# A change to a kernel

A Trainium2 kernel in raw Bass. Each change is traced through the code before it is run; then its result is given, and at the end why.

## The inputs

The reference program's inputs, by name, type and shape:

~~~text
x: float32 [8, 256, 128]
cond_1024: float32 [8, 128]
mask_BxS_ik0: int32 [8, 256]
L0_cond_norm_w: float32 [128]
L0_cond_scale_w: float32 [128, 128]
L0_cond_scale_b: float32 [128]
L0_cond_shift_w: float32 [128, 128]
L0_cond_shift_b: float32 [128]
L0_cond_qkv_w: float32 [384, 128]
L0_cond_proj_w: float32 [128, 128]
L0_cond_proj_b: float32 [128]
L0_cond_mlp_w1: float32 [1024, 128]
L0_cond_mlp_b1: float32 [1024]
L0_cond_mlp_w2: float32 [128, 512]
L0_cond_mlp_b2: float32 [128]
~~~

## The kernel

This version passes the check below. Parts that the changes do not touch are left out, as marked.

~~~python
from contextlib import ExitStack
import concourse.bass as bass
from concourse import mybir
F32 = mybir.dt.float32
F32R = mybir.dt.float32r
BF16 = mybir.dt.bfloat16
I32 = mybir.dt.int32
U32 = mybir.dt.uint32
ALU = mybir.AluOpType
ACT = mybir.ActivationFunctionType
AX = mybir.AxisListType
C = 128
B, N = 8, 256
TOK = B * N
H, D = 16, 8
MLP = 4 * C
G = H // 2
CH = 512
NC = TOK // CH
BC = CH // N
KT = N // 128
WARM = (8, 2)
VW = D + 1
EPS = 1e-6
MASKED = -float(2 ** 100)
ONES_BF16 = 0x3F803F80
Q_PARTS = [0, 0, 0, 1, 1, 2]
K_PARTS = [0, 1, 2, 0, 1, 0]
SLOTS = len(Q_PARTS)
PITCH = 8
HEAD_ROWS = D * PITCH
ROW_MASK = 55
ROW_MAX = 62
STACK_DMAS = 2 * SLOTS + 1
FIRST_DMAS = SLOTS + 1
HALVES = 2 * B
UNITS = B * G
PIECES = [(0, 1), (1, 1), (2, 2), (4, 2), (6, 2)]
NP = len(PIECES)
PART_BUFFERS = [0, 0, 1, 2, 0]
QK_BANKS = [(5, 6), (1, 2), (5, 6), (5, 6), (5, 6)]
TINY = float(2 ** -63)
PRE_SQUARE = (-1, -1, -1, 0, 2)
PRE_Q = (-1, -1, 1, 4, 6)
PRE_K = (-1, -1, 2, 5, 7)
PRE_V = (-1, -1, 3, 5, 7)
PRE_NORM = (-1, -1, -1, 0, 3)
PRE_REST_Q = (-1, -1, 2, 5, 7)
PRE_REST_K = (-1, -1, 3, 5, 7)
MT = MLP // C
LEAD = 8
P_LN_SUM, P_INVERSE_SUM, P_OVER_SUM, P_PROJECT, P_SQUARE, P_MEAN, P_LN_NORM, P_INVERSE_NORM, P_NORM, P_SHIFT, \
    P_SECOND_PART = (7, 8, 9, 10, 12, 13, 15, 16, 17, 19, 22)
RING = 3
LAG = 2
AT_INVERSE_SUM, AT_OVER_SUM, AT_PROJECT, AT_RESIDUAL, AT_SQUARE, AT_MEAN, AT_GUARD, AT_INVERSE_NORM, AT_NORM, \
    AT_SHIFT, AT_SECOND_PART = (3, 3, 5, 5, 6, 7, 7, 8, 8, 9, 9)
OUT_LAG = 3
SPLIT_PAIRS = NC * MLP // C - 2
GB = OUT_LAG + 1
V_NORM, V_SCALE_B, V_SHIFT_B, V_PROJ_B, V_B2, V_B1 = 0, 1, 2, 3, 4, 5
NVEC = V_B1 + 2 * MLP // C
def turn_position(k):
    return 4 * k + 4
def project_position(c):
    return BC * G * (c + 1) + LEAD + P_PROJECT
def square_position(c):
    return BC * G * (c + 1) + LEAD + P_MEAN
# ... lines 69 to 77 left out
ITEMS = ring_items()
SLOTS_MLP = list(range(AT_PROJECT + 1)) + ["project"] + list(range(AT_PROJECT + 1, AT_MEAN + 1)) + ["square"] + \
    list(range(AT_MEAN + 1, NC * MT))
def piece_columns(e):
    first, count = PIECES[e]
    return first // BC, slice(first % BC * N, (first % BC + count) * N)
def batches_until(e):
    return PIECES[e][0] + PIECES[e][1]
def piece_of(b):
    return b if b < BC else b // BC + 1
def item(*what):
    return ITEMS.index(what)
def build(nc, x_t, small, mask, front_w, back_w, out_t):
    o_rows = nc.dram_tensor("o_rows", [B, H, 32, N], F32).ap()
    ctx = ExitStack()
    with ctx:
        def sb(name, shape, dt=F32):
            return ctx.enter_context(nc.sbuf_tensor(name, shape, dt))
        def sem(name):
            return ctx.enter_context(nc.semaphore(name))
# ... lines 98 to 106 left out
        ones = sb("ones", [B, C])
# ... lines 108 to 111 left out
        words = sb("words", [C, 3])
# ... lines 113 to 117 left out
        any_valid = sb("any_valid", [B, 1])
        any_diag = sb("any_diag", [B, B])
        mask_add = sb("mask_add", [B, N], BF16)
        any_scale = sb("any_scale", [C, B])
        sq = sb("sq", [C, 2, CH])
        rs = sb("rs", [C, NC, CH])
        xn = sb("xn", [C, 2, CH])
        h = sb("h", [C, 2, CH])
        o_den = sb("o_den", [C, NC, CH])
        rest = sb("rest", [C, 2, 2, CH])
        parts = sb("parts", [C, 3, 2, 3, CH], BF16)
# ... lines 129 to 144 left out
        h2_lo = sb("h2_lo", [C, G // 2, CH], F32R)
        w_parts = sb("w_parts", [C, 6, CH], F32R)
        with ExitStack() as stacks:
            k_stack = stacks.enter_context(nc.sbuf_tensor("k_stack", [C, 2, G, CH], BF16))
            q_stack = stacks.enter_context(nc.sbuf_tensor("q_stack", [C, 2, G, CH], BF16))
        gated_hi = sb("gated_hi", [C, G // 2, CH], F32R)
        gated_lo = sb("gated_lo", [C, G // 2, CH], F32R)
        bank = ctx.enter_context(nc.psum_tensor("bank", [C, 8, CH], F32))
# ... lines 153 to 155 left out
        s_wa = sem("s_wa")
        s_wb = sem("s_wb")
        s_const = sem("s_const")
        s_fill_k = sem("s_fill_k")
        s_fill_q = [sem(f"s_fill_q{c}") for c in range(2)]
        s_words = sem("s_words")
        s_sig = sem("s_sig")
        s_cond = sem("s_cond")
        s_small = sem("s_small")
        s_gain = sem("s_gain")
        s_shift = sem("s_shift")
        s_any = sem("s_any")
# ... lines 168 to 175 left out
        s_qk = sem("s_qk")
        s_v = sem("s_v")
        s_part0 = [sem("s_part0_q"), sem("s_part0_k")]
        s_rest = [sem("s_rest_q"), sem("s_rest_k")]
        s_v_out = sem("s_v_out")
        s_split = [sem("s_split_q"), sem("s_split_k")]
        s_last = [sem("s_last_q"), sem("s_last_k")]
        s_ones = [sem(f"s_ones{i}") for i in range(2)]
        s_stack = [sem(f"s_stack{b}") for b in range(B)]
        s_first_k = [sem(f"s_first_k{b}") for b in range(BC)]
        s_a = sem("s_a")
        s_ad = sem("s_ad")
        s_mp = sem("s_mp")
        s_mr = [sem(f"s_mr{i}") for i in range(2)]
        s_b = sem("s_b")
        s_e = sem("s_e")
# ... lines 192 to 214 left out
        def words_of(rows):
            return rows.bitcast(F32).rearrange("p (s t) -> p s t", t=CH)
        block = ctx.enter_context(nc.Block())
        @block.sync
        def _(sp):
# ... lines 220 to 229 left out
            sp.dma_start(back[:, :], back_w).then_inc(s_wb, 16)
            def ones_rows(i):
                sp.wait_ge(s_fill_q[i], 1)
                sp.dma_start(q_stack[ROW_MASK:C:HEAD_ROWS, i, :, :],
                             ones_row[:, :].unsqueeze(1).to_broadcast([1, 2 * G, CH])).then_inc(s_ones[i], 16)
            def old_stack_read(b):
                if b >= 2 * BC:
                    sp.wait_ge(s_b, 2 * G * (b - 2 * BC + 1))
            def mask_rows(b):
                c, at = b // BC, b % BC * N
                if b % BC == 0 and c < 2:
                    sp.wait_ge(s_fill_k, c + 1)
                sp.dma_start(k_stack[ROW_MASK:C:HEAD_ROWS, c % 2, :, at:at + N],
                             mask_add[b:b + 1, :].unsqueeze(1).to_broadcast([1, 2 * G, N])).then_inc(s_stack[b], 16)
            def part_rows(b, j, stack, side, slots):
                c, at, e = b // BC, b % BC * N, piece_of(b)
                for slot in range(SLOTS):
                    if slots[slot] == j:
                        sp.dma_start(stack[slot:C:PITCH, c % 2, :, at:at + N],
                                     parts[:, PART_BUFFERS[e], side, j, at:at + N]).then_inc(s_stack[b], 16)
            def first_stacks(b):
                for j in range(3):
                    sp.wait_ge((s_part0, s_split, s_last)[j][0], b + 1)
                    part_rows(b, j, q_stack, 0, Q_PARTS)
            def stacks_of(b):
                e = piece_of(b)
                old_stack_read(b)
                mask_rows(b)
                for j in range(3):
                    sp.wait_ge((s_part0, s_split, s_last)[j][0], e + 1)
                    part_rows(b, j, q_stack, 0, Q_PARTS)
                    sp.wait_ge((s_part0, s_split, s_last)[j][1], e + 1)
                    part_rows(b, j, k_stack, 1, K_PARTS)
            def store_outputs(k):
                b, half = divmod(k, 2)
                sp.wait_ge(s_od, k + 1)
                dst = o_rows[b, 8 * half:8 * half + 8, :, :].rearrange("(q j) r t -> (j r) q t", j=4)
                sp.dma_start(dst, o_sb[:, k % 2, :].rearrange("r (q t) -> r q t", q=2)).then_inc(s_ow[k % 2], 16)
            def load_outputs(b):
                for i in range(2):
                    sp.wait_ge(s_ow[i], 16 * (b + 1))
                c, at = divmod(b, BC)
                sp.dma_start(o_num[:, c, at * N:(at + 1) * N], o_rows[b, :, 0:D, :]).then_inc(s_or[c], 16)
                sp.dma_start(o_den[:, c, at * N:(at + 1) * N],
                             o_rows[b, :, D:D + 1, :].to_broadcast([H, D, N])).then_inc(s_or[c], 16)
            sp.wait_ge(s_const, 7)
            ones_rows(0)
            sp.wait_ge(s_mask, 5)
            mask_rows(0)
            mask_rows(1)
            first_stacks(0)
            first_stacks(1)
            ones_rows(1)
            stacks_of(2)
            stacks_of(3)
            for k in range(HALVES):
                store_outputs(k)
                if k % 2:
                    load_outputs(k // 2)
                if k % 2 == 0 and k // 2 + 2 * BC < B:
                    stacks_of(k // 2 + 2 * BC)
            for b in range(B):
                c, at = b // BC, (b % BC) * N
                sp.wait_ge(s_out, b + 1)
                sp.dma_start(out_t[:, b * N:(b + 1) * N], out_sb[:, c, at:at + N]).then_inc(s_store, 16)
            sp.wait_ge(s_store, 16 * B)
        @block.gpsimd
        def _(pool):
# ... lines 298 to 309 left out
            def second_part(e, i):
                c, at = piece_columns(e)
                pool.wait_ge(s_rest[i], e + 1)
                nc.gpsimd.tensor_copy(parts[:, PART_BUFFERS[e], i, 1, at], rest[:, c % 2, i, at]).then_inc(s_split[i], 1)
            def third_part(e, i):
                c, at = piece_columns(e)
                pool.wait_ge(s_split[i], e + 1)
                nc.gpsimd.tensor_tensor(parts[:, PART_BUFFERS[e], i, 2, at], rest[:, c % 2, i, at],
                                        parts[:, PART_BUFFERS[e], i, 1, at], ALU.subtract).then_inc(s_last[i], 1)
            def later_parts(e):
                for i in range(2):
                    second_part(e, i)
                for i in range(2):
                    third_part(e, i)
            def first_k_stack(b, j):
                pool.wait_ge((s_part0, s_split, s_last)[j][1], b + 1)
                for slot in range(SLOTS):
                    if K_PARTS[slot] == j:
                        pool.dma_start(k_stack[slot:C:PITCH, 0, :, b * N:(b + 1) * N],
                                       parts[:, 0, 1, j, b * N:(b + 1) * N]).then_inc(s_first_k[b], 16)
            for j in range(3):
                first_k_stack(0, j)
            for j in range(2):
                first_k_stack(1, j)
            for i in range(2):
                third_part(1, i)
            first_k_stack(1, 2)
            for k in range(HALVES):
                pool.wait_ge(s_ad, item("scores", 4 * k + 3, 1) + 1)
                if k >= 2:
                    pool.wait_ge(s_a, item("turn", k - 2) + 1)
                neg = neg_max[:, k % 2, :, :, :]
                nc.gpsimd.tensor_copy(max_parts[:, k % 2, :, :, 0, :], neg).then_inc(s_mp, 1)
# ... lines 343 to 347 left out
                q0 = 4 * (k % 2)
                for r in range(2):
                    first = r * HEAD_ROWS + ROW_MAX
                    pool.dma_start(q_stack[first:first + 2, c % 2, q0:q0 + 4, at * N:(at + 1) * N],
                                   max_rows[G * r:G * (r + 1), k % 2, :]).then_inc(s_mr[k % 2], 16)
                if k < 3:
                    later_parts(k + 2)
                if 6 <= k < 12:
                    i, second = divmod(k - 6, 2)
                    w = w_mlp[:, i * CH:(i + 1) * CH]
                    if k == 6:
                        pool.wait_ge(s_wb, 16)
                    if second:
                        pool.wait_ge(s_w_parts, 2 * i + 1)
# ... lines 362 to 372 left out
        def _(pe):
            def scale_and_shift():
                pe.wait_ge(s_wa, 16)
                pe.wait_ge(s_cond, 3)
                nc.tensor.matmul(bank[:, 0, 0:B], scale_w, cond[:, :], start=True, stop=True)
                nc.tensor.matmul(bank[:, 0, B:2 * B], shift_w, cond[:, :], start=True, stop=True).then_inc(s_small, 1)
            def flags_by_channel():
                pe.wait_ge(s_const, 6)
                pe.wait_ge(s_mask, 3)
                pe.wait_ge(s_gain, 1)
                pe.wait_ge(s_shift, 1)
                nc.tensor.matmul(bank[:, 0, 2 * B:3 * B], ones[:, :], any_diag[:, :], start=True, stop=True).then_inc(s_small, 1)
            def keep_clock(n):
                for _ in range(n):
                    nc.tensor.matmul(bank[:, 7, 0:C], mean_w[:, :], mean_w[:, :], start=True, stop=True)
            def mean_square(e):
                c, at = piece_columns(e)
                pe.wait_ge(s_sq, e + 1)
                if e >= 2:
                    pe.wait_ge(s_inv, 2 * e - 3)
                nc.tensor.matmul(bank[:, 3 + e % 2, at], mean_w[:, :], sq[:, c % 2, at],
                                 start=True, stop=True).then_inc(s_ss, 1)
            def q_or_k(e, i):
                c, at = piece_columns(e)
                pe.wait_ge(s_h, batches_until(e))
                if e >= 2:
                    pe.wait_ge(s_rest[i], e)
                nc.tensor.matmul(bank[:, QK_BANKS[e][i], at], qkv_w[:, i * C:(i + 1) * C], h[:, c % 2, at],
                                 start=True, stop=True).then_inc(s_qk, 1)
            def values(c):
                pe.wait_ge(s_h, BC * (c + 1))
                if c >= 1:
                    pe.wait_ge(s_v_out, c)
                for t in range(0, CH, C):
                    mm = nc.tensor.matmul(bank[:, 7, t:t + C], h[:, c % 2, t:t + C],
                                          qkv_w[:, 2 * C:3 * C], start=True, stop=True)
                mm.then_inc(s_v, 1)
            def ring_bank(n):
                if n >= RING:
                    pe.wait_ge(s_ad, n - RING + 1)
                return bank[:, n % RING, :]
            def query_scores(u):
                b, g = divmod(u, G)
                c, at = b // BC, (b % BC) * N
                if u % G == 0:
                    if b < BC:
                        pe.wait_ge(s_stack[b], 16 * FIRST_DMAS)
                        pe.wait_ge(s_first_k[b], 16 * SLOTS)
                    else:
                        pe.wait_ge(s_stack[b], 16 * STACK_DMAS)
                    if u == 0:
                        pe.wait_ge(s_any, 1)
                        for s in s_rest:
                            pe.wait_ge(s, 2)
                    if b % BC == 0 and c < 2:
                        pe.wait_ge(s_ones[c], 16)
                scores = [ring_bank(item("scores", u, r)) for r in range(2)]
                for t in range(KT):
                    for r in range(2):
                        rows = slice(r * HEAD_ROWS, r * HEAD_ROWS + ROW_MAX)
                        mm = nc.tensor.matmul(scores[r][:, t * N:(t + 1) * N],
                                              q_stack[rows, c % 2, g, at + t * 128:at + (t + 1) * 128],
                                              k_stack[rows, c % 2, g, at:at + N], start=True, stop=True,
                                              tile_position=(r * HEAD_ROWS, 0))
                        if t == KT - 1:
                            mm.then_inc(s_a, 1)
# ... lines 439 to 456 left out
            def zero_outputs():
                pe.wait_ge(s_const, 8)
                pe.wait_ge(s_rest[1], NP)
                pe.wait_ge(s_v_out, NC)
                for i in range(2):
                    nc.tensor.matmul(bank[:, 6 + i, :], zero_row[:, :], ones_row[:, :], start=True, stop=True)
            def key_scores(u):
# ... lines 464 to 475 left out
                for t in range(KT):
                    for r in range(2):
                        rows = slice(r * HEAD_ROWS, (r + 1) * HEAD_ROWS)
                        mm = nc.tensor.matmul(bank[:, RING + (v + r) % RING, t * N:(t + 1) * N],
                                              k_stack[rows, c % 2, g, at + t * 128:at + (t + 1) * 128],
                                              q_stack[rows, c % 2, g, at:at + N], start=True, stop=True,
                                              tile_position=(r * HEAD_ROWS, 0))
                        if t == KT - 1:
                            mm.then_inc(s_b, 1)
            def p_times_v(q, t):
                b, g = divmod(2 * q, G)
# ... lines 487 to 534 left out
            def mlp_out(n):
# ... lines 536 to 549 left out
                pe.wait_ge(s_gated_lo, n + 1)
                nc.tensor.matmul(out, w_hi, gated_lo[:, n % GB, :], start=False, stop=(m == MT - 1)).then_inc(s_w2, 1)
            pe.wait_ge(s_const, 1)
            keep_clock(WARM[0])
            mean_square(0)
            mean_square(1)
            scale_and_shift()
            keep_clock(WARM[1])
            for i in range(2):
                q_or_k(0, i)
            flags_by_channel()
            for i in range(2):
                q_or_k(1, i)
            mean_square(2)
            values(0)
            for p in range(UNITS + LEAD):
                u = p - LEAD
                if p < UNITS:
                    query_scores(p)
                if u >= 0:
                    key_scores(u)
                for e in range(2, NP):
                    if p == PRE_SQUARE[e]:
                        mean_square(e)
                    if p == PRE_Q[e]:
                        q_or_k(e, 0)
                    if p == PRE_K[e]:
                        q_or_k(e, 1)
                    if p == PRE_V[e]:
                        values(e - 1)
                if u == 1:
                    zero_outputs()
# ... lines 582 to 603 left out
        def _(act):
            nc.scalar.preload_act_table_set("natural_log_exp_and_others")
            def square(e):
                c, at = piece_columns(e)
                act.wait_ge(s_x[e], 16)
                if c >= 2:
                    act.wait_ge(s_ss, e - 1)
                t = slice(PIECES[e][0] * N, batches_until(e) * N)
                nc.scalar.activation(sq[:, c % 2, at], x_sb[:, t], ACT.Square).then_inc(s_sq, 1)
# ... lines 613 to 617 left out
            def inverse_norm(e):
                c, at = piece_columns(e)
                act.wait_ge(s_ss, e + 1)
                nc.scalar.activation(rs[:, c, at], bank[:, 3 + e % 2, at], ACT.Ln, bias=words[:, 2:3]).then_inc(s_inv, 1)
                power_of_logarithm(rs[:, c, at], -0.5, s_inv, 2 * e + 1)
            def shifted(e):
                c, at = piece_columns(e)
                act.wait_ge(s_xn, e + 1)
                if c >= 2:
                    act.wait_ge(s_v, c - 1)
                for b in range(PIECES[e][0], batches_until(e)):
                    t = slice(b % BC * N, (b % BC + 1) * N)
                    nc.scalar.activation(h[:, c % 2, t], xn[:, c % 2, t], ACT.Identity,
                                         bias=shift[:, b:b + 1], scale=gain[:, b:b + 1]).then_inc(s_h, 1)
            def first_part(e, i):
                c, at = piece_columns(e)
                if e == NP - 1 and i == 0:
                    for b in range(BC):
                        act.wait_ge(s_stack[b], 16 * FIRST_DMAS)
                        act.wait_ge(s_first_k[b], 16 * SLOTS)
                act.wait_ge(s_qk, 2 * e + i + 1)
                nc.scalar.activation(parts[:, PART_BUFFERS[e], i, 0, at], bank[:, QK_BANKS[e][i], at],
                                     ACT.Copy).then_inc(s_part0[i], 1)
            def values(c):
                act.wait_ge(s_v, c + 1)
                nc.scalar.activation(v_all[:, BC * c:BC * (c + 1), :, :, 0:D],
                                     bank[:, 7, :].rearrange("p (b t h d) -> p b t h d", b=BC, t=KT, h=H),
                                     ACT.Copy).then_inc(s_v_out, 1)
# ... lines 646 to 650 left out
            square(0)
            act.wait_ge(s_in, 16)
            nc.scalar.activation(sig[:, :], c_sb, ACT.Exp, scale=-1.0).then_inc(s_sig, 1)
            square(1)
            act.wait_ge(s_words, 3)
            inverse_norm(0)
            inverse_norm(1)
            act.wait_ge(s_shift, 1)
            act.wait_ge(s_gain, 3)
            shifted(0)
            square(2)
            first_part(0, 0)
            first_part(0, 1)
            shifted(1)
            inverse_norm(2)
            first_part(1, 0)
            first_part(1, 1)
            square(3)
            shifted(2)
            values(0)
            inverse_norm(3)
            square(4)
            first_part(2, 0)
            shifted(3)
            first_part(2, 1)
            inverse_norm(4)
            values(1)
            first_part(3, 0)
            shifted(4)
            first_part(3, 1)
            values(2)
            first_part(4, 0)
            first_part(4, 1)
            values(3)
            def drain_output(k):
                act.wait_ge(s_pv, 2 * k + 2)
                if k >= 2:
                    act.wait_ge(s_ow[k % 2], 16 * (k // 2))
                nc.scalar.activation(o_sb[:, k % 2, :], bank[:, 6 + k % 2, :], ACT.Copy).then_inc(s_od, 1)
# ... lines 690 to 704 left out
            def shifted_2(c):
                for b in range(BC * c, BC * c + BC):
                    at = (b % BC) * N
                    act.wait_ge(s_xn2, b + 1)
                    nc.scalar.activation(h2_hi[:, c, at:at + N], xn2[:, c, at:at + N], ACT.Identity,
                                         bias=shift[:, b:b + 1]).then_inc(s_h2, 1)
            act.wait_ge(s_any, 1)
            for u in range(UNITS):
                b = u // G
                if u >= 4:
                    act.wait_ge(s_pv, u // 2 - 1)
                for par in range(2):
                    v = 2 * u + par
                    act.wait_ge(s_b, v + 1)
                    nc.scalar.activation(p_exp[:, u % 4, par, :, :],
                                         bank[:, RING + v % RING, :].rearrange("p (t q) -> p t q", t=KT),
                                         ACT.Exp, scale=any_scale[:, b:b + 1]).then_inc(s_e, 1)
                if u % 4 == 2 and 6 <= u < UNITS - 2:
                    drain_output(u // 4 - 1)
                for c in range(NC - 1):
# ... lines 725 to 768 left out
        def _(dve):
            nc.vector.memset(words[:, 0:1].bitcast(U32), ONES_BF16).then_inc(s_words, 1)
            nc.vector.memset(words[:, 1:2], 0.0).then_inc(s_words, 1)
            nc.vector.memset(words[:, 2:3], TINY).then_inc(s_words, 1)
            dve.wait_ge(s_words, 2)
            for c in range(2):
                nc.vector.tensor_copy(words_of(k_stack[:, c, :, :].rearrange("p g t -> p (g t)")),
                                      words[:, 0:1].unsqueeze(2).to_broadcast([C, 4, CH])).then_inc(s_fill_k, 1)
                if c == 0:
                    nc.vector.tensor_copy(words_of(q_stack[:, c, :, :].rearrange("p g t -> p (g t)")),
                                          words[:, 1:2].unsqueeze(2).to_broadcast([C, 4, CH])).then_inc(s_fill_q[0], 1)
            dve.wait_ge(s_in, 16)
            dve.wait_ge(s_sig, 1)
# ... lines 782 to 786 left out
            def flags():
                dve.wait_ge(s_in_mask, 16)
                nc.vector.tensor_scalar(valid[:, :], mask_sb[:, :], 0.0, None, ALU.not_equal).then_inc(s_mask, 1)
                dve.wait_ge(s_mask, 1)
                nc.vector.tensor_reduce(out=any_valid[:, :], in_=valid[:, :], axis=AX.X, op=ALU.max).then_inc(s_mask, 1)
                dve.wait_ge(s_mask, 2)
                dve.wait_ge(s_const, 5)
                nc.vector.tensor_scalar(any_diag[:, :], eye8[:, :], any_valid[:, :], None, ALU.mult).then_inc(s_mask, 1)
            def gains():
                dve.wait_ge(s_small, 1)
                nc.vector.tensor_scalar(gain[:, :], bank[:, 0, 0:B], vec[:, V_SCALE_B:V_SCALE_B + 1], 1.0,
                                        ALU.add, ALU.add).then_inc(s_gain, 1)
                nc.vector.tensor_scalar(shift[:, :], bank[:, 0, B:2 * B], vec[:, V_SHIFT_B:V_SHIFT_B + 1], None,
                                        ALU.add).then_inc(s_shift, 1)
                dve.wait_ge(s_gain, 1)
                nc.vector.tensor_scalar(gain[:, :], gain[:, :], 0.1, 10.0, ALU.max, ALU.min).then_inc(s_gain, 1)
                dve.wait_ge(s_gain, 2)
                nc.vector.tensor_scalar(gain[:, :], gain[:, :], vec[:, V_NORM:V_NORM + 1], None,
                                        ALU.mult).then_inc(s_gain, 1)
            def added_to_masked():
                nc.vector.tensor_scalar(valid[:, :], valid[:, :], 1.0, -MASKED, ALU.subtract, ALU.mult).then_inc(s_mask, 1)
                dve.wait_ge(s_mask, 4)
                nc.vector.tensor_scalar(mask_add[:, :], valid[:, :], any_valid[:, :], None, ALU.mult).then_inc(s_mask, 1)
            def norm(e):
                c, at = piece_columns(e)
                dve.wait_ge(s_inv, 2 * e + 2)
                if c >= 2:
                    dve.wait_ge(s_h, batches_until(e) - 2 * BC)
                t = slice(PIECES[e][0] * N, batches_until(e) * N)
                nc.vector.scalar_tensor_tensor(out=xn[:, c % 2, at], in0=rs[:, c, at], scalar=1 / EPS, in1=x_sb[:, t],
                                               op0=ALU.min, op1=ALU.mult).then_inc(s_xn, 1)
            def rest_of(e, i):
                c, at = piece_columns(e)
                if c >= 2:
                    dve.wait_ge(s_last[i], e - 1)
                dve.wait_ge(s_part0[i], e + 1)
                nc.vector.tensor_tensor(rest[:, c % 2, i, at], bank[:, QK_BANKS[e][i], at], parts[:, PART_BUFFERS[e], i, 0, at],
                                        ALU.subtract).then_inc(s_rest[i], 1)
            def second_part(e, i):
                c, at = piece_columns(e)
                dve.wait_ge(s_rest[i], e + 1)
                nc.vector.tensor_copy(parts[:, 0, i, 1, at], rest[:, 0, i, at]).then_inc(s_split[i], 1)
            def third_part(e, i):
                c, at = piece_columns(e)
                dve.wait_ge(s_split[i], e + 1)
                nc.vector.tensor_tensor(parts[:, 0, i, 2, at], rest[:, 0, i, at], parts[:, 0, i, 1, at],
                                        ALU.subtract).then_inc(s_last[i], 1)
# ... lines 834 to 850 left out
            def drain_output(k):
                dve.wait_ge(s_pv, 2 * k + 2)
                dve.wait_ge(s_od, k)
                dve.wait_ge(s_ow[k % 2], 16 * (k // 2))
                nc.vector.tensor_copy(o_sb[:, k % 2, :], bank[:, 6 + k % 2, :]).then_inc(s_od, 1)
# ... lines 856 to 884 left out
                    nc.vector.scalar_tensor_tensor(out=out_sb[:, c, at:at + N], in0=bank[:, 6 + c % 2, at:at + N],
                                                   scalar=vec[:, V_B2:V_B2 + 1], in1=y[:, c, at:at + N],
                                                   op0=ALU.add, op1=ALU.add).then_inc(s_out, 1)
            gains()
            norm(0)
            norm(1)
            flags()
            added_to_masked()
            for i in range(2):
                rest_of(0, i)
            for i in range(2):
                second_part(0, i)
            for i in range(2):
                third_part(0, i)
            for i in range(2):
                rest_of(1, i)
            for i in range(2):
                second_part(1, i)
            dve.wait_ge(s_small, 2)
            nc.vector.tensor_scalar(any_scale[:, :], bank[:, 0, 2 * B:3 * B], D ** -0.5, None, ALU.mult).then_inc(s_any, 1)
            norm(2)
            for p in range(UNITS + LEAD):
                if p < UNITS:
# ... lines 908 to 910 left out
                for e in range(2, NP):
                    if p == PRE_NORM[e]:
                        norm(e)
                    if p == PRE_REST_Q[e]:
                        rest_of(e, 0)
                    if p == PRE_REST_K[e]:
                        rest_of(e, 1)
                if p == UNITS - 2 + LEAD:
                    drain_output(HALVES - 2)
                for c in range(NC - 1):
# ... lines 921 to 971 left out
def kernel(x, cond_1024, mask_BxS_ik0, L0_cond_norm_w, L0_cond_scale_w, L0_cond_scale_b, L0_cond_shift_w,
# ... lines 973 to 994 left out
    args = [nc.dram_tensor(name, a.shape, mybir.dt.from_np(a.dtype), kind="ExternalInput").ap()
            for name, a in arrays.items()]
    out_t = nc.dram_tensor("out_t", (C, TOK), F32, kind="ExternalOutput").ap()
# ... lines 998 to 1001 left out
~~~

## The check

Each version is built for the chip and then run in the instruction-level simulator with its race detector on. The run must end, and the outputs must be finite and agree with the reference within bounds. A version can fail by a data race, a semaphore race, a deadlock, NaN or inf, wrong values, a read of memory that it has not written, or a refusal by the build. The simulator fills memory that was never written with NaN and refuses most reads of bytes that still belong to an earlier tile. The race detector takes semaphore waits and drains, with what follows from them, as order. Queue order serves between TensorE's matmuls and transposes, except in the row-tile case below; on another engine it does not order a compute instruction's write after an earlier compute instruction's read, whatever the distance. It also counts as data races, when nothing orders them, two engines on one PSUM bank and 32-partition quadrant, reads included; two matmuls from different row tiles of one tiling mode into one bank and quadrant; and two Pool instructions in which different Q7 cores both read or both write the same 16 partitions, the cores being counted from each operand's start partition. A wait on an engine's compute instruction covers its earlier compute instructions. Most reads of SBUF or PSUM bytes last written under another tensor's name are refused, padding included.

## Change 1, to the kernel above

~~~diff
--- before.py
+++ after.py
@@ -19,7 +19,7 @@
 NC = TOK // CH
 BC = CH // N
 KT = N // 128
-WARM = (8, 2)
+WARM = (8, 6)
 VW = D + 1
 EPS = 1e-6
 MASKED = -float(2 ** 100)
@@ -31,22 +31,23 @@
 HEAD_ROWS = D * PITCH
 ROW_MASK = 55
 ROW_MAX = 62
-STACK_DMAS = 2 * SLOTS + 1
+STACK_DMAS = 2 * SLOTS + BC
 FIRST_DMAS = SLOTS + 1
+STACKS = 3
 HALVES = 2 * B
 UNITS = B * G
 PIECES = [(0, 1), (1, 1), (2, 2), (4, 2), (6, 2)]
 NP = len(PIECES)
 PART_BUFFERS = [0, 0, 1, 2, 0]
-QK_BANKS = [(5, 6), (1, 2), (5, 6), (5, 6), (5, 6)]
+QK_BANKS = [(5, 6), (7, 4), (5, 6), (5, 6), (5, 6)]
 TINY = float(2 ** -63)
-PRE_SQUARE = (-1, -1, -1, 0, 2)
-PRE_Q = (-1, -1, 1, 4, 6)
-PRE_K = (-1, -1, 2, 5, 7)
-PRE_V = (-1, -1, 3, 5, 7)
-PRE_NORM = (-1, -1, -1, 0, 3)
-PRE_REST_Q = (-1, -1, 2, 5, 7)
-PRE_REST_K = (-1, -1, 3, 5, 7)
+PRE_SQUARE = (-1, -1, -1, 1, 3)
+PRE_Q = (-1, -1, 2, 5, 8)
+PRE_K = (-1, -1, 3, 6, 8)
+PRE_V = (1, 4, 6, 8)
+PRE_NORM = (-1, -1, -1, 3, 6)
+PRE_REST_Q = (-1, -1, 4, 7, 9)
+PRE_REST_K = (-1, -1, 5, 8, 9)
 MT = MLP // C
 LEAD = 8
 P_LN_SUM, P_INVERSE_SUM, P_OVER_SUM, P_PROJECT, P_SQUARE, P_MEAN, P_LN_NORM, P_INVERSE_NORM, P_NORM, P_SHIFT, \
@@ -118,7 +119,7 @@
         any_valid = sb("any_valid", [B, 1])
         any_diag = sb("any_diag", [B, B])
         mask_add = sb("mask_add", [B, N], BF16)
-        any_scale = sb("any_scale", [C, B])
+        any_all = sb("any_all", [C, B])
         sq = sb("sq", [C, 2, CH])
         rs = sb("rs", [C, NC, CH])
         xn = sb("xn", [C, 2, CH])
@@ -145,8 +146,8 @@
         h2_lo = sb("h2_lo", [C, G // 2, CH], F32R)
         w_parts = sb("w_parts", [C, 6, CH], F32R)
         with ExitStack() as stacks:
-            k_stack = stacks.enter_context(nc.sbuf_tensor("k_stack", [C, 2, G, CH], BF16))
-            q_stack = stacks.enter_context(nc.sbuf_tensor("q_stack", [C, 2, G, CH], BF16))
+            k_stack = stacks.enter_context(nc.sbuf_tensor("k_stack", [C, STACKS, G, CH], BF16))
+            q_stack = stacks.enter_context(nc.sbuf_tensor("q_stack", [C, STACKS, G, CH], BF16))
         gated_hi = sb("gated_hi", [C, G // 2, CH], F32R)
         gated_lo = sb("gated_lo", [C, G // 2, CH], F32R)
         bank = ctx.enter_context(nc.psum_tensor("bank", [C, 8, CH], F32))
@@ -156,8 +157,8 @@
         s_wa = sem("s_wa")
         s_wb = sem("s_wb")
         s_const = sem("s_const")
-        s_fill_k = sem("s_fill_k")
-        s_fill_q = [sem(f"s_fill_q{c}") for c in range(2)]
+        s_fill_k = [sem(f"s_fill_k{c}") for c in range(STACKS)]
+        s_fill_q = [sem(f"s_fill_q{c}") for c in range(STACKS)]
         s_words = sem("s_words")
         s_sig = sem("s_sig")
         s_cond = sem("s_cond")
@@ -180,8 +181,8 @@
         s_v_out = sem("s_v_out")
         s_split = [sem("s_split_q"), sem("s_split_k")]
         s_last = [sem("s_last_q"), sem("s_last_k")]
-        s_ones = [sem(f"s_ones{i}") for i in range(2)]
-        s_stack = [sem(f"s_stack{b}") for b in range(B)]
+        s_ones = [sem(f"s_ones{i}") for i in range(STACKS)]
+        s_stack = [sem(f"s_stack{e}") for e in range(NP)]
         s_first_k = [sem(f"s_first_k{b}") for b in range(BC)]
         s_a = sem("s_a")
         s_ad = sem("s_ad")
@@ -232,34 +233,34 @@
                 sp.wait_ge(s_fill_q[i], 1)
                 sp.dma_start(q_stack[ROW_MASK:C:HEAD_ROWS, i, :, :],
                              ones_row[:, :].unsqueeze(1).to_broadcast([1, 2 * G, CH])).then_inc(s_ones[i], 16)
-            def old_stack_read(b):
-                if b >= 2 * BC:
-                    sp.wait_ge(s_b, 2 * G * (b - 2 * BC + 1))
             def mask_rows(b):
                 c, at = b // BC, b % BC * N
-                if b % BC == 0 and c < 2:
-                    sp.wait_ge(s_fill_k, c + 1)
-                sp.dma_start(k_stack[ROW_MASK:C:HEAD_ROWS, c % 2, :, at:at + N],
-                             mask_add[b:b + 1, :].unsqueeze(1).to_broadcast([1, 2 * G, N])).then_inc(s_stack[b], 16)
-            def part_rows(b, j, stack, side, slots):
-                c, at, e = b // BC, b % BC * N, piece_of(b)
+                sp.dma_start(k_stack[ROW_MASK:C:HEAD_ROWS, c % STACKS, :, at:at + N],
+                             mask_add[b:b + 1, :].unsqueeze(1).to_broadcast([1, 2 * G, N])).then_inc(s_stack[piece_of(b)], 16)
+            def part_rows(e, j, stack, side, slots):
+                c, at = piece_columns(e)
                 for slot in range(SLOTS):
                     if slots[slot] == j:
-                        sp.dma_start(stack[slot:C:PITCH, c % 2, :, at:at + N],
-                                     parts[:, PART_BUFFERS[e], side, j, at:at + N]).then_inc(s_stack[b], 16)
+                        sp.dma_start(stack[slot:C:PITCH, c % STACKS, :, at],
+                                     parts[:, PART_BUFFERS[e], side, j, at]).then_inc(s_stack[e], 16)
             def first_stacks(b):
                 for j in range(3):
                     sp.wait_ge((s_part0, s_split, s_last)[j][0], b + 1)
                     part_rows(b, j, q_stack, 0, Q_PARTS)
-            def stacks_of(b):
-                e = piece_of(b)
-                old_stack_read(b)
-                mask_rows(b)
-                for j in range(3):
-                    sp.wait_ge((s_part0, s_split, s_last)[j][0], e + 1)
-                    part_rows(b, j, q_stack, 0, Q_PARTS)
-                    sp.wait_ge((s_part0, s_split, s_last)[j][1], e + 1)
-                    part_rows(b, j, k_stack, 1, K_PARTS)
+            def stacks_of(e, j):
+                if j == 0:
+                    c = PIECES[e][0] // BC
+                    if c >= STACKS:
+                        sp.wait_ge(s_b, 2 * BC * G * (c - STACKS + 1))
+                    else:
+                        ones_rows(c)
+                        sp.wait_ge(s_fill_k[c], 1)
+                    for i in range(BC):
+                        mask_rows(BC * c + i)
+                sp.wait_ge((s_part0, s_split, s_last)[j][0], e + 1)
+                part_rows(e, j, q_stack, 0, Q_PARTS)
+                sp.wait_ge(*((s_part0[1], batches_until(e)), (s_split[1], e + 1), (s_last[1], e + 1))[j])
+                part_rows(e, j, k_stack, 1, K_PARTS)
             def store_outputs(k):
                 b, half = divmod(k, 2)
                 sp.wait_ge(s_od, k + 1)
@@ -274,20 +275,24 @@
                              o_rows[b, :, D:D + 1, :].to_broadcast([H, D, N])).then_inc(s_or[c], 16)
             sp.wait_ge(s_const, 7)
             ones_rows(0)
+            sp.wait_ge(s_fill_k[0], 1)
             sp.wait_ge(s_mask, 5)
-            mask_rows(0)
-            mask_rows(1)
-            first_stacks(0)
-            first_stacks(1)
-            ones_rows(1)
-            stacks_of(2)
-            stacks_of(3)
+            for b in range(BC):
+                mask_rows(b)
+            for b in range(BC):
+                first_stacks(b)
+            for e in (2, 3):
+                for j in range(3):
+                    stacks_of(e, j)
             for k in range(HALVES):
+                if k == 3:
+                    stacks_of(NP - 1, 0)
                 store_outputs(k)
                 if k % 2:
                     load_outputs(k // 2)
-                if k % 2 == 0 and k // 2 + 2 * BC < B:
-                    stacks_of(k // 2 + 2 * BC)
+                if k == 3:
+                    stacks_of(NP - 1, 1)
+                    stacks_of(NP - 1, 2)
             for b in range(B):
                 c, at = b // BC, (b % BC) * N
                 sp.wait_ge(s_out, b + 1)
@@ -329,11 +334,11 @@
                                        parts[:, 0, 1, j, b * N:(b + 1) * N]).then_inc(s_first_k[b], 16)
             for j in range(3):
                 first_k_stack(0, j)
-            for j in range(2):
-                first_k_stack(1, j)
+            first_k_stack(1, 0)
             for i in range(2):
                 third_part(1, i)
-            first_k_stack(1, 2)
+            for j in range(1, 3):
+                first_k_stack(1, j)
             for k in range(HALVES):
                 pool.wait_ge(s_ad, item("scores", 4 * k + 3, 1) + 1)
                 if k >= 2:
@@ -348,10 +353,15 @@
                 q0 = 4 * (k % 2)
                 for r in range(2):
                     first = r * HEAD_ROWS + ROW_MAX
-                    pool.dma_start(q_stack[first:first + 2, c % 2, q0:q0 + 4, at * N:(at + 1) * N],
+                    pool.dma_start(q_stack[first:first + 2, c % STACKS, q0:q0 + 4, at * N:(at + 1) * N],
                                    max_rows[G * r:G * (r + 1), k % 2, :]).then_inc(s_mr[k % 2], 16)
                 if k < 3:
                     later_parts(k + 2)
+                if k == 0:
+                    nc.gpsimd.memset(k_stack[:, 2, :, :].rearrange("p g t -> p (g t)").bitcast(U32), ONES_BF16)\
+                      .then_inc(s_fill_k[2], 1)
+                    nc.gpsimd.memset(q_stack[:, 2, :, :].rearrange("p g t -> p (g t)").bitcast(U32), 0)\
+                      .then_inc(s_fill_q[2], 1)
                 if 6 <= k < 12:
                     i, second = divmod(k - 6, 2)
                     w = w_mlp[:, i * CH:(i + 1) * CH]
@@ -379,9 +389,7 @@
             def flags_by_channel():
                 pe.wait_ge(s_const, 6)
                 pe.wait_ge(s_mask, 3)
-                pe.wait_ge(s_gain, 1)
-                pe.wait_ge(s_shift, 1)
-                nc.tensor.matmul(bank[:, 0, 2 * B:3 * B], ones[:, :], any_diag[:, :], start=True, stop=True).then_inc(s_small, 1)
+                nc.tensor.matmul(bank[:, 1, 0:B], ones[:, :], any_diag[:, :], start=True, stop=True).then_inc(s_small, 1)
             def keep_clock(n):
                 for _ in range(n):
                     nc.tensor.matmul(bank[:, 7, 0:C], mean_w[:, :], mean_w[:, :], start=True, stop=True)
@@ -390,18 +398,22 @@
                 pe.wait_ge(s_sq, e + 1)
                 if e >= 2:
                     pe.wait_ge(s_inv, 2 * e - 3)
+                if e == 3:
+                    pe.wait_ge(s_rest[1], 2)
                 nc.tensor.matmul(bank[:, 3 + e % 2, at], mean_w[:, :], sq[:, c % 2, at],
                                  start=True, stop=True).then_inc(s_ss, 1)
             def q_or_k(e, i):
                 c, at = piece_columns(e)
                 pe.wait_ge(s_h, batches_until(e))
                 if e >= 2:
-                    pe.wait_ge(s_rest[i], e)
+                    pe.wait_ge(s_rest[i], e if e > 2 else 1)
                 nc.tensor.matmul(bank[:, QK_BANKS[e][i], at], qkv_w[:, i * C:(i + 1) * C], h[:, c % 2, at],
                                  start=True, stop=True).then_inc(s_qk, 1)
             def values(c):
                 pe.wait_ge(s_h, BC * (c + 1))
-                if c >= 1:
+                if c == 0:
+                    pe.wait_ge(s_rest[0], 2)
+                else:
                     pe.wait_ge(s_v_out, c)
                 for t in range(0, CH, C):
                     mm = nc.tensor.matmul(bank[:, 7, t:t + C], h[:, c % 2, t:t + C],
@@ -414,25 +426,22 @@
             def query_scores(u):
                 b, g = divmod(u, G)
                 c, at = b // BC, (b % BC) * N
-                if u % G == 0:
+                if u % G == 0 and (b < BC or b % BC == 0):
+                    e = piece_of(b)
+                    pe.wait_ge(s_stack[e], 16 * (FIRST_DMAS if b < BC else STACK_DMAS))
                     if b < BC:
-                        pe.wait_ge(s_stack[b], 16 * FIRST_DMAS)
                         pe.wait_ge(s_first_k[b], 16 * SLOTS)
-                    else:
-                        pe.wait_ge(s_stack[b], 16 * STACK_DMAS)
-                    if u == 0:
+                    if b % BC == 0 and c < STACKS:
+                        pe.wait_ge(s_ones[c], 16)
+                    if b == 0:
                         pe.wait_ge(s_any, 1)
-                        for s in s_rest:
-                            pe.wait_ge(s, 2)
-                    if b % BC == 0 and c < 2:
-                        pe.wait_ge(s_ones[c], 16)
                 scores = [ring_bank(item("scores", u, r)) for r in range(2)]
                 for t in range(KT):
                     for r in range(2):
                         rows = slice(r * HEAD_ROWS, r * HEAD_ROWS + ROW_MAX)
                         mm = nc.tensor.matmul(scores[r][:, t * N:(t + 1) * N],
-                                              q_stack[rows, c % 2, g, at + t * 128:at + (t + 1) * 128],
-                                              k_stack[rows, c % 2, g, at:at + N], start=True, stop=True,
+                                              q_stack[rows, c % STACKS, g, at + t * 128:at + (t + 1) * 128],
+                                              k_stack[rows, c % STACKS, g, at:at + N], start=True, stop=True,
                                               tile_position=(r * HEAD_ROWS, 0))
                         if t == KT - 1:
                             mm.then_inc(s_a, 1)
@@ -477,8 +486,8 @@
                     for r in range(2):
                         rows = slice(r * HEAD_ROWS, (r + 1) * HEAD_ROWS)
                         mm = nc.tensor.matmul(bank[:, RING + (v + r) % RING, t * N:(t + 1) * N],
-                                              k_stack[rows, c % 2, g, at + t * 128:at + (t + 1) * 128],
-                                              q_stack[rows, c % 2, g, at:at + N], start=True, stop=True,
+                                              k_stack[rows, c % STACKS, g, at + t * 128:at + (t + 1) * 128],
+                                              q_stack[rows, c % STACKS, g, at:at + N], start=True, stop=True,
                                               tile_position=(r * HEAD_ROWS, 0))
                         if t == KT - 1:
                             mm.then_inc(s_b, 1)
@@ -552,22 +561,23 @@
             pe.wait_ge(s_const, 1)
             keep_clock(WARM[0])
             mean_square(0)
+            scale_and_shift()
             mean_square(1)
-            scale_and_shift()
+            flags_by_channel()
             keep_clock(WARM[1])
             for i in range(2):
                 q_or_k(0, i)
-            flags_by_channel()
             for i in range(2):
                 q_or_k(1, i)
             mean_square(2)
-            values(0)
             for p in range(UNITS + LEAD):
                 u = p - LEAD
                 if p < UNITS:
                     query_scores(p)
                 if u >= 0:
                     key_scores(u)
+                if p == PRE_V[0]:
+                    values(0)
                 for e in range(2, NP):
                     if p == PRE_SQUARE[e]:
                         mean_square(e)
@@ -575,7 +585,7 @@
                         q_or_k(e, 0)
                     if p == PRE_K[e]:
                         q_or_k(e, 1)
-                    if p == PRE_V[e]:
+                    if p == PRE_V[e - 1]:
                         values(e - 1)
                 if u == 1:
                     zero_outputs()
@@ -629,15 +639,23 @@
                     t = slice(b % BC * N, (b % BC + 1) * N)
                     nc.scalar.activation(h[:, c % 2, t], xn[:, c % 2, t], ACT.Identity,
                                          bias=shift[:, b:b + 1], scale=gain[:, b:b + 1]).then_inc(s_h, 1)
-            def first_part(e, i):
-                c, at = piece_columns(e)
-                if e == NP - 1 and i == 0:
-                    for b in range(BC):
-                        act.wait_ge(s_stack[b], 16 * FIRST_DMAS)
-                        act.wait_ge(s_first_k[b], 16 * SLOTS)
-                act.wait_ge(s_qk, 2 * e + i + 1)
-                nc.scalar.activation(parts[:, PART_BUFFERS[e], i, 0, at], bank[:, QK_BANKS[e][i], at],
-                                     ACT.Copy).then_inc(s_part0[i], 1)
+            def first_part_q(e):
+                c, at = piece_columns(e)
+                if e == NP - 1:
+                    for i in range(BC):
+                        act.wait_ge(s_stack[i], 16 * FIRST_DMAS)
+                        act.wait_ge(s_first_k[i], 16 * SLOTS)
+                act.wait_ge(s_qk, 2 * e + 1)
+                nc.scalar.activation(parts[:, PART_BUFFERS[e], 0, 0, at], bank[:, QK_BANKS[e][0], at],
+                                     ACT.Copy).then_inc(s_part0[0], 1)
+            def first_part_k(e):
+                act.wait_ge(s_qk, 2 * e + 2)
+                if e == 0:
+                    act.wait_ge(s_any, 1)
+                for b in range(PIECES[e][0], batches_until(e)):
+                    t = slice(b % BC * N, (b % BC + 1) * N)
+                    nc.scalar.activation(parts[:, PART_BUFFERS[e], 1, 0, t], bank[:, QK_BANKS[e][1], t],
+                                         ACT.Copy, scale=any_all[:, b:b + 1]).then_inc(s_part0[1], 1)
             def values(c):
                 act.wait_ge(s_v, c + 1)
                 nc.scalar.activation(v_all[:, BC * c:BC * (c + 1), :, :, 0:D],
@@ -651,36 +669,36 @@
             square(0)
             act.wait_ge(s_in, 16)
             nc.scalar.activation(sig[:, :], c_sb, ACT.Exp, scale=-1.0).then_inc(s_sig, 1)
+            act.wait_ge(s_words, 3)
             square(1)
-            act.wait_ge(s_words, 3)
             inverse_norm(0)
             inverse_norm(1)
             act.wait_ge(s_shift, 1)
             act.wait_ge(s_gain, 3)
             shifted(0)
             square(2)
-            first_part(0, 0)
-            first_part(0, 1)
+            first_part_q(0)
+            first_part_k(0)
             shifted(1)
+            first_part_q(1)
+            first_part_k(1)
             inverse_norm(2)
-            first_part(1, 0)
-            first_part(1, 1)
             square(3)
             shifted(2)
             values(0)
             inverse_norm(3)
             square(4)
-            first_part(2, 0)
+            first_part_q(2)
             shifted(3)
-            first_part(2, 1)
+            first_part_k(2)
             inverse_norm(4)
             values(1)
-            first_part(3, 0)
+            first_part_q(3)
             shifted(4)
-            first_part(3, 1)
+            first_part_k(3)
             values(2)
-            first_part(4, 0)
-            first_part(4, 1)
+            first_part_q(4)
+            first_part_k(4)
             values(3)
             def drain_output(k):
                 act.wait_ge(s_pv, 2 * k + 2)
@@ -708,9 +726,7 @@
                     act.wait_ge(s_xn2, b + 1)
                     nc.scalar.activation(h2_hi[:, c, at:at + N], xn2[:, c, at:at + N], ACT.Identity,
                                          bias=shift[:, b:b + 1]).then_inc(s_h2, 1)
-            act.wait_ge(s_any, 1)
             for u in range(UNITS):
-                b = u // G
                 if u >= 4:
                     act.wait_ge(s_pv, u // 2 - 1)
                 for par in range(2):
@@ -718,7 +734,7 @@
                     act.wait_ge(s_b, v + 1)
                     nc.scalar.activation(p_exp[:, u % 4, par, :, :],
                                          bank[:, RING + v % RING, :].rearrange("p (t q) -> p t q", t=KT),
-                                         ACT.Exp, scale=any_scale[:, b:b + 1]).then_inc(s_e, 1)
+                                         ACT.Exp, scale=D ** -0.5).then_inc(s_e, 1)
                 if u % 4 == 2 and 6 <= u < UNITS - 2:
                     drain_output(u // 4 - 1)
                 for c in range(NC - 1):
@@ -773,7 +789,7 @@
             dve.wait_ge(s_words, 2)
             for c in range(2):
                 nc.vector.tensor_copy(words_of(k_stack[:, c, :, :].rearrange("p g t -> p (g t)")),
-                                      words[:, 0:1].unsqueeze(2).to_broadcast([C, 4, CH])).then_inc(s_fill_k, 1)
+                                      words[:, 0:1].unsqueeze(2).to_broadcast([C, 4, CH])).then_inc(s_fill_k[c], 1)
                 if c == 0:
                     nc.vector.tensor_copy(words_of(q_stack[:, c, :, :].rearrange("p g t -> p (g t)")),
                                           words[:, 1:2].unsqueeze(2).to_broadcast([C, 4, CH])).then_inc(s_fill_q[0], 1)
@@ -815,13 +831,26 @@
                 t = slice(PIECES[e][0] * N, batches_until(e) * N)
                 nc.vector.scalar_tensor_tensor(out=xn[:, c % 2, at], in0=rs[:, c, at], scalar=1 / EPS, in1=x_sb[:, t],
                                                op0=ALU.min, op1=ALU.mult).then_inc(s_xn, 1)
-            def rest_of(e, i):
+            def rest_of_q(e):
                 c, at = piece_columns(e)
                 if c >= 2:
-                    dve.wait_ge(s_last[i], e - 1)
-                dve.wait_ge(s_part0[i], e + 1)
-                nc.vector.tensor_tensor(rest[:, c % 2, i, at], bank[:, QK_BANKS[e][i], at], parts[:, PART_BUFFERS[e], i, 0, at],
-                                        ALU.subtract).then_inc(s_rest[i], 1)
+                    dve.wait_ge(s_last[0], e - 1)
+                dve.wait_ge(s_part0[0], e + 1)
+                nc.vector.tensor_tensor(rest[:, c % 2, 0, at], bank[:, QK_BANKS[e][0], at],
+                                        parts[:, PART_BUFFERS[e], 0, 0, at], ALU.subtract).then_inc(s_rest[0], 1)
+            def rest_of_k(e):
+                c, at = piece_columns(e)
+                if c >= 2:
+                    dve.wait_ge(s_last[1], e - 1)
+                for b in range(PIECES[e][0], batches_until(e)):
+                    t = slice(b % BC * N, (b % BC + 1) * N)
+                    dve.wait_ge(s_part0[1], b + 1)
+                    done = nc.vector.scalar_tensor_tensor(out=rest[:, c % 2, 1, t], in0=bank[:, QK_BANKS[e][1], t],
+                                                          scalar=any_all[:, b:b + 1],
+                                                          in1=parts[:, PART_BUFFERS[e], 1, 0, t],
+                                                          op0=ALU.mult, op1=ALU.subtract)
+                    if b == batches_until(e) - 1:
+                        done.then_inc(s_rest[1], 1)
             def second_part(e, i):
                 c, at = piece_columns(e)
                 dve.wait_ge(s_rest[i], e + 1)
@@ -885,23 +914,23 @@
                     nc.vector.scalar_tensor_tensor(out=out_sb[:, c, at:at + N], in0=bank[:, 6 + c % 2, at:at + N],
                                                    scalar=vec[:, V_B2:V_B2 + 1], in1=y[:, c, at:at + N],
                                                    op0=ALU.add, op1=ALU.add).then_inc(s_out, 1)
+            flags()
             gains()
             norm(0)
+            dve.wait_ge(s_small, 2)
+            nc.vector.tensor_copy(any_all[:, :], bank[:, 1, 0:B]).then_inc(s_any, 1)
             norm(1)
-            flags()
             added_to_masked()
-            for i in range(2):
-                rest_of(0, i)
-            for i in range(2):
-                second_part(0, i)
+            rest_of_q(0)
+            second_part(0, 0)
+            rest_of_k(0)
+            second_part(0, 1)
             for i in range(2):
                 third_part(0, i)
-            for i in range(2):
-                rest_of(1, i)
-            for i in range(2):
-                second_part(1, i)
-            dve.wait_ge(s_small, 2)
-            nc.vector.tensor_scalar(any_scale[:, :], bank[:, 0, 2 * B:3 * B], D ** -0.5, None, ALU.mult).then_inc(s_any, 1)
+            rest_of_q(1)
+            second_part(1, 0)
+            rest_of_k(1)
+            second_part(1, 1)
             norm(2)
             for p in range(UNITS + LEAD):
                 if p < UNITS:
@@ -912,9 +941,9 @@
                     if p == PRE_NORM[e]:
                         norm(e)
                     if p == PRE_REST_Q[e]:
-                        rest_of(e, 0)
+                        rest_of_q(e)
                     if p == PRE_REST_K[e]:
-                        rest_of(e, 1)
+                        rest_of_k(e)
                 if p == UNITS - 2 + LEAD:
                     drain_output(HALVES - 2)
                 for c in range(NC - 1):
~~~

### Trace

1. Hunks in order.
- Constants: WARM becomes (8, 6), STACK_DMAS 14, STACKS 3, QK_BANKS[1] = (7, 4); PRE_* positions move later and PRE_V is indexed by chunk.
- Tensors: `any_scale` becomes `any_all`; both stacks get three slots.
- Semaphores: `s_fill_k`, `s_fill_q` and `s_ones` are per slot, `s_stack` per piece.
- Sync: stack DMAs go per piece, with `stacks_of(e, j)` split around k == 3.
- Pool: `first_k_stack` is reordered, max rows go to `c % STACKS`, and two memsets fill slot 2.
- PE: flags go to bank 1, `mean_square`, `q_or_k` and `values` waits change, and start-up is reordered.
- ACT: `first_part` is split into `first_part_q` and `first_part_k`, the latter once per batch with scale `any_all`; exp has a constant scale.
- DVE: `rest_of` is split into `rest_of_q` and `rest_of_k`, the latter per batch; start-up is reordered.

2. Stack counts. Pieces 0 and 1 each get one mask DMA and six q DMAs on `s_stack[e]`: 7 = FIRST_DMAS. Pieces 2 to 4 get two masks plus 12 parts: 14 = STACK_DMAS. `query_scores` waits 16 times those values, once per chunk from c = 1. The counts agree.

3. Slot reuse. Chunks 0, 1 and 2 use slots 0, 1 and 2; chunk 3 uses slot 0. `sp.wait_ge(s_b, 2 * BC * G * (c - STACKS + 1))` is 32 at c = 3, so key scores of units 0 to 15 are done, and query scores precede them on PE. SP holds there before store 3. The key scores of unit 15 need output drains only up to k = 1, whose stores are not behind that wait. Stacks for piece 4 are first needed at p = 48; store 3 needs unit 18. No cycle shows in these lines.

4. Slot 2 fill. Pool memsets k_stack and q_stack slot 2 at k = 0. SP waits `s_fill_q[2]` inside `ones_rows(2)` and `s_fill_k[2]` before the masks. The max-row DMAs for chunk 2 follow scores whose matmuls waited on `s_stack[3]`, so they come after the fill. The value 0x3F803F80 has 23 significant bits, so even a passage through fp32 keeps it exact.

5. Bank 1 and bank 0. Are the flags in bank 1 read before scores overwrite them? The DVE copy waits `s_small` 2 and increments `s_any`; PE waits `s_any` at b == 0, which also covers the earlier `gains` reads of bank 0. Removing the `s_gain` and `s_shift` waits is harmless, since flags no longer write bank 0.

6. Banks 7 and 4 for piece 1. `q_or_k(1, 1)` overwrites bank 4 after `s_h >= 2`, which follows ACT's Ln of piece 1. `mean_square(3)` waits `s_rest[1] >= 2`; `values(0)` waits `s_rest[0] >= 2`. Both reuses are ordered after the DVE reads, and those follow the ACT reads.

7. `any_all` as an operand. DVE writes it and later reads it as a pointer scalar. ACT waits `s_any` in `first_part_k(0)`, and DVE then waits `s_part0[1] >= 1`, so the write is ordered before the read through ACT. The `scalar_tensor_tensor` has one PSUM tensor input, in0; in1 and the scalar are in SBUF. The operands are legal on that count.

8. `s_part0[1]` now counts batches: 1, 2, 4, 6, 8. SP waits `batches_until(e)`, Pool waits b + 1 for b < 2, and DVE waits b + 1. The values are right. What does the finer count permit?

For piece 2, `first_part_k(2)` issues two activations on `bank[:, QK_BANKS[e][1], t]`, both in bank 6: b = 2 reads columns 0:256 and raises `s_part0[1]` to 3; b = 3 reads columns 256:512 and raises it to 4.

`rest_of_k(2)` on DVE does `dve.wait_ge(s_part0[1], b + 1)`, which is 3 for b = 2, then reads bank 6 columns 0:256. At that moment ACT's second activation, on the same bank and all four quadrants, may be running.

9. Does anything else order that pair? Before it, DVE also waits `s_part0[0] >= 3` in `rest_of_q(2)`, met by `first_part_q(2)`, which ACT issues earlier. `c >= 2` is false for piece 2, so there is no `s_last` wait. The wait for 4 comes only after the first read is issued. The score maxima at p = 5 follow PE's query scores for batch 0, which wait on stack 0 and not on piece 2. In the other direction, ACT waits only `s_qk >= 6` before its loop and nothing on DVE between the two activations.

So ACT's read for b = 3 and DVE's read for b = 2 are unordered both ways. The Trainium skill's PSUM page states that a ScalarE read with a VectorE read on one bank and quadrant collides even at disjoint columns, and that colliding readers mostly get wrong data. The check counts it as a data race.

In the old code one activation covered both batches and DVE waited for it, so the pair was ordered. Pieces 0 and 1 have one batch each and are clean; piece 4 repeats the overlap in bank 6.

10. Remaining places. `q_or_k(4, 0)` now sits at p = 8 after `key_scores(0)`. The waits at the head of `key_scores` are left out, so whether one asks for `s_rest[0]` at NP by unit 0 cannot be settled. That point comes later than p = 5. A full SBUF total cannot be formed from the printed lines; the stacks add 16 KiB per partition.

Arithmetic: with no valid key, k parts become 0 and scores 0, so exp with the constant scale gives the same uniform weights. The values would agree.

11. Weighing. The bank 6 overlap between ACT's second `first_part_k(2)` activation and DVE's first `rest_of_k(2)` instruction rests on printed lines alone, and nothing orders it. It is met before the unseen `key_scores` waits could matter. The forecast is a data race, as a PSUM bank conflict.

Verdict before the run: it fails with a data race (chance of passing: 6 in 100).

### Result

The version failed with a data race.

~~~text
PsumBankConflict: PSUM bank conflict (core 0): DVE READ(bank) and the earlier Activation READ(bank) both use PSUM bank 6, partitions 0-31, and nothing orders them: the earlier instruction is Activation instruction #29 and engine DVE is only synchronized with Activation instructions through #28.
Prior Instruction I-1947 : ACT Activation out=[dt.bfloat16@parts_set+4864:[[9216, 128], [1, 256]]] in=[dt.float32@bank_set+3328:[[4096, 128], [1, 256]], 0, dt.float32@any_all_set+3:[[8, 128], [1, 1]], 0] func=ActivationFunctionType.Copy  update:S[s_part0_k]++1
Current Instruction I-2566 : DVE TensorScalarPtr wait:S[s_part0_k]>=3 out=[dt.float32@rest_set+1536:[[2048, 128], [1, 256]]] in=[dt.float32@bank_set+3072:[[4096, 128], [1, 256]], dt.float32@any_all_set+2:[[8, 128], [1, 1]], dt.bfloat16@parts_set+4608:[[9216, 128], [1, 256]]] op0=AluOpType.mult reverse0=False op1=AluOpType.subtract reverse1=False apply_transpose=False is_tensor_scalar_addr=False is_scalar_tensor_tensor=True is_tensor_tensor_scan=False negate_second_output=False 
~~~

## Trying a fix

Steps 8 and 9 found this fault. Activation #29 is the b = 3 copy of `first_part_k(2)`, reading bank 6 from column 256. The DVE instruction is the b = 2 read in `rest_of_k(2)`; its `s_part0[1]` wait for 3 covers only #28. Waiting for `batches_until(e)` supplies the missing order, in piece 4 too.

~~~diff
--- before.py
+++ after.py
@@ -845,5 +845,5 @@
                 for b in range(PIECES[e][0], batches_until(e)):
                     t = slice(b % BC * N, (b % BC + 1) * N)
-                    dve.wait_ge(s_part0[1], b + 1)
+                    dve.wait_ge(s_part0[1], batches_until(e))
                     done = nc.vector.scalar_tensor_tensor(out=rest[:, c % 2, 1, t], in0=bank[:, QK_BANKS[e][1], t],
                                                           scalar=any_all[:, b:b + 1],
~~~

The DVE reads now wait for counts 1, 2, 4, 6 and 8, so both activations of a piece end before either DVE read. ACT waits for no DVE result between those activations, so this adds no cycle, and no space or increment changes. What remains is the late `q_or_k(4, 0)` at p = 8: a left-out wait in `key_scores(0)` for `s_rest[0]` at NP would deadlock. That is the main risk, and a smaller one than a pass. Chance of passing: 77 in 100.

The patched version deadlocked.

~~~text
DeadlockException: Deadlock detected!
simulate(): machine quiescent with 21 timeline(s) still parked — deadlock:
  core 0 I-123: parked on SemWait { wait: SyncWait { sync_type: semaphore, id: 138, ant_name: Some("s_split_q"), wait_mode: sem_ge_imm, wait_value: Some(4), wait_reg: None }, receive_overhead_ns: 0 }
  core 0 I-1972: parked on SemWait { wait: SyncWait { sync_type: semaphore, id: 131, ant_name: Some("s_qk"), wait_mode: sem_ge_imm, wait_value: Some(10), wait_reg: None }, receive_overhead_ns: 8 }
  core 0 I-1973: parked on DeviceAcquire { device: Engine { engine: Activation, component: WAIT_STAGE }, role: OTHER, parts: DeviceParts { mask: 65535, mode: 0 } }
  core 0 I-1975: parked on DeviceAcquire { device: Engine { engine: Activation, component: WAIT_STAGE }, role: OTHER, parts: DeviceParts { mask: 65535, mode: 0 } }
[cut]
~~~

### A second try, on top of the first

The first fault is gone; a deadlock that it hid now shows. I-1972 is ACT's wait for `s_qk` at 10 in `first_part_k(4)`. ACT passed 9, so `q_or_k(4, 0)` ran. `q_or_k(4, 1)`, next on PE at p = 8, lacks `s_rest[1]` at 4, since `shifted(4)` already gave `s_h` 8. That count comes from `rest_of_k(3)`, which the change put at p = 8 on DVE, likely behind the copy of turn 1 (`turn_position(1)` is 8), whose matmul PE likely issues after the `PRE_K` calls. Pool then lacks turn 1's rows, so `s_split_q` stays below 4. The rest must come before p = 8. Its inputs, `q_or_k(3, 1)` and `norm(4)`, stand at p = 6, so p = 7 serves and moves no matmul. The other entries keep their order.

~~~diff
--- before.py
+++ after.py
@@ -48,5 +48,5 @@
 PRE_NORM = (-1, -1, -1, 3, 6)
 PRE_REST_Q = (-1, -1, 4, 7, 9)
-PRE_REST_K = (-1, -1, 5, 8, 9)
+PRE_REST_K = (-1, -1, 5, 7, 9)
 MT = MLP // C
 LEAD = 8
~~~

At p = 7 DVE needs `s_part0[1]` at 6, which follows `shifted(4)` and `q_or_k(3, 1)`, both fed by p = 6 or earlier, and `s_last[1]` at 2. So `s_rest[1]` reaches 4 before turn 1, and `q_or_k(4, 1)` and `values(3)` can run. Counts and buffers stay the same. The rests of piece 4 at p = 9 need Pool's part for k = 0 only. The left-out turn code and later waits remain the risk, a moderate one. Chance of passing: 80 in 100.

The patched version passed the check.

The run confirms the patched version in the simulator; it was not run on a chip. Both faults are cured: the wait orders the bank 6 reads, and the earlier rest feeds `q_or_k(4, 1)`. Given up is the overlap of ACT's second k copy with DVE's first k rest in two-batch pieces. The places of turn 1 on PE and DVE were guessed from left-out lines; the pass fits that guess without proving it.

## Why change 1 failed

The rule that decides the first fault is that two engines on one PSUM bank and quadrant must be ordered, reads included. It stands in the check and in the Trainium skill's PSUM page. Before the change, one activation covered both batches of a piece, so DVE's wait for it was enough.

The second fault has its own rule: when engines work in program order, a result that one engine waits for must be placed before any instruction of the producer that needs something the waiting engine issues later. `q_or_k(4, 1)` needs the k rest of piece 3. Before the change that rest stood at p = 5 and the matmul at p = 7; the change put both at p = 8.

A chip is exposed to the first fault too: that page reports collisions of ScalarE reads with VectorE reads, even at disjoint columns, mostly returning wrong data. Whether these two instructions overlap in time on a chip was not tested.

The trace in hindsight. Steps 8 and 9 decided the first fault and hold. The numbers 7 and 14 for the stack DMAs, 32 for `s_b`, 6 for `s_qk`, 3 and 4 for `s_part0[1]` and 16 KiB of stack growth hold on a recount.

The second fault escaped the trace. Step 10 looked at p = 8 but asked only about `s_rest[0]` in the left-out head of `key_scores`. ACT had got past `s_qk` at 9, so `q_or_k(4, 0)` had run and no such wait held it back, contrary to the main risk in the first forecast. What was missed is printed: `q_or_k(4, 1)` waits for `s_rest[1]` at 4, and `PRE_REST_K[3]` stood at the same position 8. What holds DVE there ahead of that rest is in left-out lines. The patched version keeps `q_or_k(4, 0)` at p = 8.

The space total that step 10 left unformed was no obstacle, since the patched version passed.

To carry over. When one instruction on a PSUM bank is split into several that each raise the semaphore, check that another engine's reader of the same bank and quadrant is ordered against each of them, before or after, and not just against the one for its own columns, because reads at disjoint columns of one bank and quadrant still collide. Waiting for the last increment is one way. When positions in two engines' schedules move, check also that the producer can reach each result without needing anything that the waiting engine issues after its wait; at an equal position, the order within that position on both engines decides.
